# A change to a kernel

A Trainium2 kernel in raw Bass. Each change is traced through the code before it is run; then its result is given, and at the end why.

## The inputs

From the reference program:

~~~python
kernel_name = 'mk_gnn_ffn_d1_gnn_r32_29fac0'
~~~

The reference program's inputs, by name, type and shape:

~~~text
x: float32 [3125, 256]
src: int32 [50000]
dst: int32 [50000]
edge_weight: float32 [50000]
L0_gnn_W: float32 [256, 256]
L0_gnn_b: float32 [256]
L0_ffn_sW1: float32 [256, 256]
L0_ffn_sb1: float32 [256]
L0_ffn_sW2: float32 [256, 128]
L0_ffn_sb2: float32 [128]
L0_ffn_sW3: float32 [128, 256]
L0_ffn_sb3: float32 [256]
L0_ffn_eW1: float32 [4, 256, 128]
L0_ffn_eb1: float32 [4, 128]
L0_ffn_eW2: float32 [4, 128, 64]
L0_ffn_eb2: float32 [4, 64]
L0_ffn_eW3: float32 [4, 64, 256]
L0_ffn_eb3: float32 [4, 256]
L0_ffn_gW: float32 [256, 4]
L0_ffn_gb: float32 [4]
~~~

## The kernel

This version passes the check below. Parts that the changes do not touch are left out, as marked.

~~~python
from collections import namedtuple
from contextlib import ExitStack
import concourse.bass as bass
from concourse import mybir
P = 128
F32 = mybir.dt.float32
I32 = mybir.dt.int32
ALU = mybir.AluOpType
ACT = mybir.ActivationFunctionType
AX_X = mybir.AxisListType.X
LN_EPS = 1e-5
N_NODES, N_EDGES, D = 3125, 50000, 256
KD = D // P
N_TILES = -(-N_NODES // P)
TAIL = N_NODES - (N_TILES - 1) * P
PAIR = 2 * P
# ... lines 17 to 19 left out
COLS = 392
# ... lines 21 to 29 left out
BATCH = 12
QUADS = 3
N_BATCHES = -(-G_CHUNKS // BATCH)
BASES = 4 * N_BATCHES
BELOW = MARGIN
REACH = STEP * (BATCH - 1) + 2 * MARGIN + STEP
RAW_BATCHES = 2
RING = 3
KEEP = 6
ROW_SLOTS = RING * BATCH
WIN = 5
HI = N_TILES
GROUP = 4
BLOCK = 16
STEPS_A, STEPS_B, LOOK = 7, 8, 12
THRESH = STEPS_A * STEPS_B
# ... lines 46 to 52 stand in the diff
REC0 = [sum(LOADED[:v]) for v in range(len(DENSE))]
N_WINDOWS = sum(LOADED)
LAST_PAD = N_NODES - 1 + WIN
CHECK0 = G_NODES // STEP - 5
N_CHECK = N_CHUNKS - CHECK0
assert N_EDGES == N_NODES * P // STEP and max(WINDOWS) < THRESH
def chunk_at(b, pos):
    order = [TRIPLE * g + i for i in range(TRIPLE) for g in range(4)]
    order = [j for j in order if b * BATCH + j < G_CHUNKS]
    return order[pos]
def batch_size(b):
    return min(BATCH, G_CHUNKS - b * BATCH)
def quad(b, i):
    return [(pos, chunk_at(b, pos)) for pos in range(batch_size(b)) if chunk_at(b, pos) % TRIPLE == i]
def batches_of(u):
    lo, hi = u.tile * P, u.tile * P + u.tok
    step = STEP * BATCH
# ... lines 70 to 75 stand in the diff
def block_of(v, g):
    return [(w, t0 // BLOCK) for w, t0, _ in BLOCKS].index((v, g * GROUP // BLOCK))
# ... lines 78 to 88 stand in the diff
        pieces += [("mult", v, h) for h in range(HI)]
    names = ("lin", "turn", "l1a", "l1b", "l1c", "l2", "tgt", "spr", "l3")
    waiting = {"G": list(GATHERED), "D": list(DENSE)}
    open_units, merged = [], []
    def put(engine, at, *item):
        orders[engine].append((at, len(orders[engine]), item))
    def after(item, plus=0.0):
        return done[item] + plus if item in done else 1e9
    def batch_ready(b):
        t = gather[b]
        if b > 0:
            t = max(t, after(("batch", b - 1), 0.9))
# ... lines 101 to 103 left out
    def data_ready(u):
        if u.kind == "G":
            return after(("batch", batches_of(u)[-1]), 0.9)
# ... lines 107 to 110 left out
    def step_ready(name, u):
        q = units.index(u)
        before = units[q - 1] if q else None
        def free(step, plus):
            return after((step, before), plus) if before else 0.0
        return {"lin": lambda: max(after(("merge", u), 0.9) if u.kind == "G" else 0.0, free("lin", 0.8)),
                "turn": lambda: max(after(("lin", u), 3.6), free("tgt", 0.6)),
                "l1a": lambda: max(after(("turn", u), 0.8), free("l2", 1.3)),
                "l1b": lambda: 0.0,
                "l1c": lambda: after(("l1a", u), 1.0),
                "l2": lambda: after(("l1c", u), 1.0),
                "tgt": lambda: after(("l1a", u), 5.0),
                "spr": lambda: max(after(("tgt", u), 0.6), free("l3", 0.8)),
                "l3": lambda: max(after(("spr", u), 1.0), after(("l2", u), 1.9))}[name]()
    def piece_ready(item):
# ... lines 126 to 132 stand in the diff
        if h:
            return 0.0
        t = after(("build", max(k for k, (w, g) in enumerate(GROUPS) if w == v)), 1.0)
        return max(t, after(("lin", DENSE[v - 1]))) if v else t
    def cost(item):
        name = item[0]
        if name in ("batch", "build"):
            return 1.65 if name == "batch" else 1.13
        u = DENSE[item[1]] if name == "mult" else item[1]
        half = u.tok / PAIR
# ... lines 143 to 145 left out
    while batches or pieces or open_units or waiting["G"] or waiting["D"]:
        ready = []
        if batches:
            ready.append((batch_ready(*batches[0]), 0, ("batch",) + batches[0]))
        for rank, (u, left) in enumerate(open_units):
            ready.append((step_ready(left[0], u), 2 + rank, (left[0], u)))
        if len(open_units) < 2:
            for u in [waiting[kind][0] for kind in "DG" if waiting[kind]]:
                ready.append((start_ready(u), 1, ("merge" if u.kind == "G" else "lin", u)))
        if pieces:
            ready.append((piece_ready(pieces[0]), 9, pieces[0]))
        now = max(now, min(r[0] for r in ready))
        _, _, item = min((r for r in ready if r[0] <= now), key=lambda r: (r[1], r[0]))
        name, of = item[0], item[1]
        if name == "batch":
            batches.pop(0)
        elif name in ("build", "mult"):
            pieces.pop(0)
        elif of not in units:
            units.append(of)
            waiting[of.kind].pop(0)
            open_units.append((of, list(names if name == "merge" else names[1:])))
        else:
            left = next(l for u, l in open_units if u == of)
            left.pop(0)
            open_units = [(u, l) for u, l in open_units if l]
        begin, now = now, now + cost(item)
        done[item] = now
        put("pe", begin, *item)
        if name == "batch":
            b = of
            put("dve", max(after(("batch", b - RING), 0.05) if b >= RING else 0.0, begin - 6.0),
                "select", b)
            put("dve", max([begin - 5.0] + ([done[("merge", u)] + 0.05 for u in users_of(b - KEEP)]
                                            if b >= KEEP else [])), "place", b)
            put("act", now + 0.1, "windows", b)
        elif name == "build":
            v, g = GROUPS[of]
            if g * GROUP % BLOCK == 0:
                put("dve", max(0.0, begin - 5.5), "records", block_of(v, g))
# ... lines 186 to 191 stand in the diff
        elif name == "merge":
            put("act", now + 0.1, "sums", of)
        elif name == "lin":
            put("dve", begin - 2.0, "bias", of)
            put("dve", now + 0.1, "residual", of)
            put("act", now + 1.7, "std", of)
            put("dve", now + 2.2, "norm", of)
        elif name == "turn":
            put("act", now + 0.1, "xt", of)
        elif name == "l1a":
            put("dve", begin + 0.5, "route", of)
            put("act", begin + 1.2, "ex", of)
            put("dve", begin + 2.6, "rank", of)
            put("act", now + 0.1, "h1a", of)
            put("act", max(now + 0.2, begin + 3.6), "gex", of)
            put("dve", max(now + 0.3, begin + 4.6), "mix", of)
        elif name == "l1b":
            put("act", max(now + 0.1, done[("l1a", of)] + 0.9), "h1b", of)
        elif name == "l1c":
            put("act", max(now + 0.1, done[("l1a", of)] + 1.5), "h1", of)
        elif name == "l2":
            put("act", now + 0.1, "h2", of)
        elif name == "tgt":
            put("dve", now + 0.1, "turned", of)
        elif name == "spr":
            put("dve", max(now + 0.1, done[("l2", of)] + 1.0), "weigh", of)
        elif name == "l3":
# ... lines 219 to 224 stand in the diff
          ew1, b1, sw2, ew2, b2, sw3, ew3, b3, gate_w, gate_b, out, force_general=False):
    table = nc.dram_tensor("normalised_rows", [N_NODES, D], F32)
    assert len(UNITS) == len(GATHERED) + len(DENSE)
    assert any(unit.tok == PAIR for unit in UNITS[:UNITS.index(DENSE[-1])])
    with ExitStack() as ctx:
        def sb(name, shape, dt=F32):
            return ctx.enter_context(nc.sbuf_tensor(name, shape, dt))
        def bank(name):
# ... lines 233 to 235 left out
        x_sb = sb("x_sb", [P, N_TILES, D])
        xn_all = sb("xn_all", [P, N_TILES, D])
# ... lines 238 to 248 left out
        src_first = sb("src_first", [P, RAW_BATCHES * BATCH], I32)
        src_all = sb("src_all", [P, COLS], I32)
        dst_i = sb("dst_i", [P, COLS], I32)
# ... lines 252 to 254 left out
        w_all = sb("w_all", [P, COLS])
        starts = sb("starts", [P, COLS])
        rel = sb("rel", [P, BASES, TRIPLE])
        posn = sb("posn", [P, N_BATCHES])
        batch_at = sb("batch_at", [P, N_BATCHES])
        in_window = sb("in_window", [P, 1])
        slots = sb("slots", [P, SLOT])
        faults = sb("faults", [P, 8])
        fault = sb("fault", [P, 1])
        worst = sb("worst", [1, 1])
# ... lines 265 to 270 stand in the diff
        rows = sb("rows", [P, ROW_SLOTS, D])
        select = sb("select", [P, RING, BATCH, SLOT])
        windows = sb("windows", [P, KEEP, D])
        place = sb("place", [P, KEEP, REACH])
        records = sb("records", [P, N_WINDOWS + GROUP, 3], I32)
        hi_i = sb("hi_i", [P, N_WINDOWS], I32)
        lo_i = sb("lo_i", [P, N_WINDOWS], I32)
        hi_f = sb("hi_f", [P, N_WINDOWS])
        lo_f = sb("lo_f", [P, N_WINDOWS])
        wn_f = sb("wn_f", [P, N_WINDOWS])
        low_1h = sb("low_1h", [P, RING, GROUP, P])
        high_1h = sb("high_1h", [P, RING, GROUP, HI])
        node_1h = sb("node_1h", [P, RING, GROUP, WIN])
        high_node = sb("high_node", [P, RING, GROUP, HI, WIN])
        dense = sb("dense", [P, HI, max(WINDOWS) * WIN])
# ... lines 286 to 292 stand in the diff
        top_row = sb("top_row", [P, P])
        ones = sb("ones", [P, P])
        before = sb("before", [P, E, E])
        owner = sb("owner", [P, 2, P])
        gnn_wt_sb = sb("gnn_wt_sb", [P, KD, D])
        gnn_b_sb = sb("gnn_b_sb", [P, D])
        sw1_sb = sb("sw1_sb", [P, KD, D])
        ew1_sb = sb("ew1_sb", [P, KD, E, P])
# ... lines 301 to 304 left out
        sw3_sb = sb("sw3_sb", [P, D])
        ew3_sb = sb("ew3_sb", [P, 2, D])
        b3_sb = sb("b3_sb", [P, D])
        gate_w_sb = sb("gate_w_sb", [P, KD, E])
        gate_b_sb = sb("gate_b_sb", [P, E])
        sums = [sb(f"sums{k}", [P, KD, PAIR]) for k in range(2)]
        u = WorkingSet()
        u.x1 = [sb(f"x1_{k}", [P, 2, D]) for k in range(2)]
# ... lines 313 to 316 left out
        u.xn = sb("xn", [P, 2, D])
        u.xt = sb("xt", [P, KD, PAIR])
# ... lines 319 to 335 left out
        u.mix_t = sb("mix_t", [P, PAIR])
        u.h1 = sb("h1", [P, H1, PAIR])
        u.h2 = sb("h2", [P, 3, PAIR])
        u.y = sb("y", [P, 2, D])
# ... lines 340 to 345 left out
        window_ps = bank("window_ps")
# ... lines 347 to 351 left out
        u.hid_ps = [bank(f"hid{k}_ps") for k in range(2)]
# ... lines 353 to 356 left out
        groups = [(4 * g, 4) for g in range(6)] + [(N_TILES - 1, 1)]
        s_x = [sem(f"s_x{g}") for g in range(len(groups))]
# ... lines 359 to 376 left out
        s_normed_v = sem("s_normed_v")
# ... lines 378 to 383 left out
        s_row_normed_v = sem("s_row_normed_v")
# ... lines 385 to 391 left out
        s_smaller_n = sem("s_smaller_n")
        s_counted = sem("s_counted")
        s_begin = sem("s_begin")
# ... lines 395 to 400 left out
        s_table = sem("s_table")
# ... lines 402 to 406 left out
        s_windows = sem("s_windows")
        s_merged = sem("s_merged")
        s_records = [sem(f"s_records{i}") for i in range(len(BLOCKS))]
# ... lines 410 to 423 left out
            "ahead tied tied_before glow gex order rank kept ktotal kinv mix mix_turned mixt "
            "h1a h1b h1 l2 h2 spread mixed end y").split()
        s = {n: sem("ffn_" + n) for n in steps_of_unit}
        s_l1 = [sem(f"s_l1_{k}") for k in range(3)]
        s_held = {n: sem(f"s_held_{n}") for n in ("pool", "pe", "dve")}
        s_gen_rows = [sem(f"s_gen_rows{j}") for j in range(GEN)]
        s_gen_idx = sem("s_gen_idx")
        s_gen_rel = sem("s_gen_rel")
# ... lines 432 to 439 stand in the diff
            return [min(unit.tok - t * P, P) for t in range(unit.T)]
        def stores_of(unit):
            return 1 if unit.tok % P == 0 else 2
        def stores_before(n):
            return sum(stores_of(unit) for unit in UNITS[:n])
        def gathered_before(n):
            return sum(unit.kind == "G" for unit in UNITS[:n])
        def rows_wait(b, i):
            return 16 * sum(len(quad(c, i)) for c in range(b % RING, b + 1, RING))
        @block.sync
        def _(sp):
            sp.dma_start(src_first[:, :], src[:, 0:RAW_BATCHES * BATCH]).then_inc(s_first_src, 16)
            sp.dma_start(dst_i[:, CHECK0:N_CHUNKS - 1], dst[:, CHECK0:N_CHUNKS - 1]).then_inc(s_dense_edges, 16)
            for g, (t0, n) in enumerate(groups):
                if n == 4:
                    sp.dma_start(x_sb[:, t0:t0 + n, :],
                                 x[t0 * P:(t0 + n) * P, :].rearrange("(t p) d -> p t d", p=P)
                                 ).then_inc(s_x[g], 16)
                    if g == 3:
                        sp.dma_start(dst_i[:, 0:CHECK0], dst[:, 0:CHECK0]).then_inc(s_edges, 16)
                else:
                    sp.wait_ge(s_pad, 1)
                    sp.dma_start(x_sb[0:TAIL, t0, :], x[t0 * P:N_NODES, :]).then_inc(s_x[g], 16)
            sp.dma_start(nxt_i[:, 0:N_CHECK - 1], nxt[:, CHECK0:N_CHUNKS - 1]).then_inc(s_nxt, 16)
            sp.dma_start(src_all[:, 0:N_CHUNKS - 1], src).then_inc(s_src, 16)
            sp.dma_start(w_all[:, 0:N_CHUNKS - 1], wgt).then_inc(s_wgt, 16)
            def load(dst_ap, src_ap):
                sp.dma_start(dst_ap, src_ap).then_inc(s_w, 16)
            def load_records(i):
                v, t0, n = BLOCKS[i]
                if t0 == 0:
                    sp.wait_ge(s_begin_i, v + 1)
                with sp.Fori(0, n, GROUP) as t:
                    _, begins = nc.values_load_multi_w_load_instructions(
                        begin_i[0:1, v, bass.ds(t + t0, GROUP)], engines=[sp.engine], min_val=0,
                        max_val=N_EDGES - P, skip_runtime_bounds_check_because=
                        "VectorE takes the minimum with the last begin, and counts are not negative")
                    for k, at in enumerate(begins):
                        sp.dma_start(records[:, bass.ds(t + (REC0[v] + t0 + k), 1), :].rearrange(
                            "p t c -> p (t c)"), rec[bass.ds(at, P), :]).then_inc(s_records[i], 16)
            def load_weights():
                sp.wait_ge(s_pad, 2)
                load(gnn_b_sb[:, :], gnn_b.to_broadcast([P, D]))
# ... lines 483 to 493 left out
                load(b3_sb[0:E + 1, :], b3)
            def store(n):
                unit = UNITS[n]
                sp.wait_ge(s["y"], n + 1)
                whole, at = unit.tok // P, unit.tile * P
                sp.dma_start(out[at:at + whole * P, :].rearrange("(t p) d -> p t d", p=P),
                             u.y[:, 0:whole, :]).then_inc(s_out, 16)
                if whole < unit.T:
# ... lines 502 to 510 stand in the diff
                    stored += 1
            for n in range(stored, len(UNITS)):
                store(n)
            sp.wait_ge(s_out, 16 * stores_before(len(UNITS)))
            for i in range(len(BLOCKS)):
                sp.wait_ge(s_records[i], 16 * BLOCKS[i][2])
        @block.gpsimd
        def _(pool):
            pool.iota(starts[:, :], pattern=[[STEP, COLS]], base=-MARGIN, channel_multiplier=0,
# ... lines 520 to 538 left out
            for b in range(RAW_BATCHES):
                for i in range(QUADS):
                    for pos, j in quad(b, i):
                        c = b * BATCH + j
                        pool.indirect_dma_start(
                            rows[:, b * BATCH + pos, :], None, x[:, :],
# ... lines 545 to 547 left out
            pool.wait_ge(s_table, 16 * len(groups))
            pool.wait_ge(s_flag, 1)
            with pool.If(pool.value_load(flag[0:1, 0:1], min_val=0, max_val=1)):
                for b in range(RAW_BATCHES, N_BATCHES):
                    for i in range(QUADS):
                        slot = b % RING * QUADS + i
                        if b >= RING:
                            pool.wait_ge(s_used[slot], b // RING)
                        for pos, j in quad(b, i):
                            c = b * BATCH + j
                            pool.indirect_dma_start(
                                rows[:, b % RING * BATCH + pos, :], None, table[:, :],
                                bass.IndirectOffsetOnAxis(ap=src_all[:, c:c + 1], axis=0)
# ... lines 561 to 567 stand in the diff
                    for j in range(GEN):
                        pool.indirect_dma_start(
                            rows[:, j, :], None, table[:, :],
                            bass.IndirectOffsetOnAxis(ap=src_now[:, j:j + 1], axis=0)
                        ).then_inc(s_gen_rows[j], 16)
        @block.scalar
        def _(act):
            last_chunk = slice(N_CHUNKS - 1, N_CHUNKS)
            act.wait_ge(s_pad, 1)
            act.dma_start(dst_i[0:TAIL_EDGES, last_chunk], dst_tail).then_inc(s_dense_edges, 16)
            act.dma_start(nxt_i[0:TAIL_EDGES, N_CHECK - 1:N_CHECK], nxt_tail).then_inc(s_nxt, 16)
            act.dma_start(w_all[0:TAIL_EDGES, last_chunk], wgt_tail).then_inc(s_wgt, 16)
            act.dma_start(src_all[0:TAIL_EDGES, last_chunk], src_tail).then_inc(s_src, 16)
# ... lines 581 to 587 stand in the diff
                else:
                    act.dma_start(table[t0 * P:N_NODES, :], xn_all[0:TAIL, t0, :]).then_inc(s_table, 16)
            def normalise_rows(b):
                c = slice(b * BATCH, (b + 1) * BATCH)
                act.wait_ge(s_row_var, b + 1)
# ... lines 593 to 599 stand in the diff
            for g, (t0, n) in enumerate(groups):
                r = P if n == 4 else TAIL
                act.wait_ge(s_var0, g + 1)
                act.activation(std0[0:r, t0:t0 + n], mv0[0:r, t0:t0 + n, 1], ACT.Sqrt,
                               bias=eps[0:r, :]).then_inc(s_std0, 1)
                if g:
                    store_table(g - 1)
                act.wait_ge(s_shift0, g + 1)
                for t in range(t0, t0 + ACT_TILES[g]):
# ... lines 609 to 611 left out
            store_table(len(groups) - 1)
            for b in range(RAW_BATCHES):
                normalise_rows(b)
            def copy_windows(b):
                full = P if batch_size(b) == BATCH else SLOT * len(quad(b, 0))
# ... lines 617 to 619 left out
                act.activation(windows[0:full, b % KEEP, :], window_ps[0:full, 0:D],
                               ACT.Copy).then_inc(s_windows, 1)
# ... lines 622 to 632 left out
            def copy_sums(n):
                unit = UNITS[n]
                if unit.kind == "G":
# ... lines 636 to 664 left out
            def relu1(q, k):
# ... lines 666 to 669 left out
                for m in (2 * k, 2 * k + 1):
                    last = act.activation(u.h1[:, m, 0:tok],
                                          by_half(u.hid_ps[k % 2])[:, m % 2, 0:tok],
                                          ACT.Relu, bias=b1_sb[:, m:m + 1])
                last.then_inc(s[("h1a", "h1b", "h1")[k]], 1)
            def relu2(q):
# ... lines 676 to 679 left out
                act.activation(u.h2[:, 0, 0:tok], u.hid_ps[1][:, 0:tok], ACT.Relu,
                               bias=b2_sb[:, 0:1])
                for k in range(2):
                    last = act.activation(u.h2[:, 1 + k, 0:tok],
                                          by_half(u.hid_ps[0])[:, k, 0:tok],
# ... lines 685 to 687 left out
            with act.If(act.value_load(flag[0:1, 0:1], min_val=0, max_val=1)):
                for name, what in ORDER["act"]:
                    q = UNITS.index(what) if what in UNITS else what
# ... lines 691 to 706 left out
                    else:
                        relu1(q, ("h1a", "h1b", "h1").index(name))
# ... lines 709 to 711 left out
                    copy_turned(q)
                    gates_exp(q)
                    relu1(q, 0)
                    weights_exp(q)
                    relu1(q, 1)
                    relu1(q, 2)
                    relu2(q)
        @block.tensor
# ... lines 720 to 726 stand in the diff
            pe.wait_ge(s_edge, 1)
            pe.matmul(u.tok_ps[:, 0:BASES], top_row[:, :],
                      dst_f[:, 0:BASES * TRIPLE:TRIPLE], start=True, stop=True)
            for g in range(4):
                last = pe.matmul(u.mid_ps[SLOT * g:SLOT * (g + 1), 0:N_BATCHES], top_row[:, 0:SLOT],
                                 dst_f[:, TRIPLE * g:BASES * TRIPLE:BATCH], start=True, stop=True)
            last.then_inc(s_base, 1)
# ... lines 734 to 749 stand in the diff
                    for pos, j in quad(b, i):
                        g = j // TRIPLE
                        final = b * BATCH + j + 1 == G_CHUNKS or i == TRIPLE - 1
                        last = pe.matmul(window_ps[SLOT * g:SLOT * (g + 1), 0:D],
                                         select[:, b % RING, j, :],
                                         rows[:, b % RING * BATCH + pos, :], start=(i == 0), stop=final)
                    last.then_inc(s_used[b % RING * QUADS + i], 1)
            def merge(n):
                unit = UNITS[n]
                mine = batches_of(unit)
                pe.wait_ge(s_windows, mine[-1] + 1)
# ... lines 761 to 764 left out
                for b in mine:
                    full = P if batch_size(b) == BATCH else SLOT * len(quad(b, 0))
                    at = STEP * BATCH * b - BELOW
                    lo, hi = max(lo_node, at), min(lo_node + unit.tok, at + REACH)
                    for k in range(KD):
                        last = pe.matmul(
                            gathered_ps[:, k * PAIR + lo - lo_node:k * PAIR + hi - lo_node],
# ... lines 772 to 787 left out
            def multiply(v, h):
                if h == 0:
                    pe.wait_ge(s_build_copied, sum(w <= v for w, _ in GROUPS))
                    if v:
                        pe.wait_ge(s_copied["D"], v)
                tok = DENSE[v].tok
                for k in range(KD):
                    last = pe.matmul(dense_ps[:, k * PAIR:k * PAIR + tok],
# ... lines 796 to 800 left out
            def linear(q, ready, count):
# ... lines 802 to 804 left out
                pe.wait_ge(ready, count)
                if q:
                    pe.wait_ge(s["x1"], q)
                for t, r in enumerate(rows_of(unit)):
                    for k in range(KD):
                        last = pe.matmul(gathered_ps[0:r, t * D:(t + 1) * D],
# ... lines 811 to 813 left out
            def turn(q):
# ... lines 815 to 817 left out
                for t in range(UNITS[q].T):
                    for k in range(KD):
                        last = pe.transpose(u.mid_ps[:, k * PAIR + t * P:k * PAIR + (t + 1) * P],
# ... lines 821 to 830 left out
            def layer1(q, b):
# ... lines 832 to 836 left out
                for m in (2 * b, 2 * b + 1):
                    for k in range(KD):
                        w = sw1_sb[:, k, m * P:(m + 1) * P] if m < 2 else ew1_sb[:, k, m - 2, :]
                        last = pe.matmul(by_half(u.hid_ps[b % 2])[:, m % 2, 0:tok],
# ... lines 841 to 843 left out
            def layer2(q):
                tok = UNITS[q].tok
                pe.wait_ge(s["h1"], q + 1)
                for k in range(KD):
                    pe.matmul(u.hid_ps[1][:, 0:tok], sw2_sb[:, k, :], u.h1[:, k, 0:tok],
                              start=(k == 0), stop=(k == KD - 1))
                for e in range(E):
                    low = 64 * (e % 2)
                    last = pe.matmul(by_half(u.hid_ps[0])[low:low + 64, e // 2, 0:tok],
# ... lines 853 to 869 left out
            def layer3(q):
                pe.wait_ge(s["mixed"], q + 1)
                for t, r in enumerate(rows_of(UNITS[q])):
                    o = u.tok_ps[0:r, t * D:(t + 1) * D]
                    c = slice(t * P, t * P + r)
                    pe.matmul(o, u.h2[:, 0, c], sw3_sb[:, :], start=True, stop=False)
                    for k in range(2):
                        pe.matmul(o, u.h2[:, 1 + k, c], ew3_sb[:, k, :], start=False, stop=False)
                    last = pe.matmul(o, u.mix_t[:, c], b3_sb[:, :], start=False, stop=True)
                last.then_inc(s["end"], 1)
            with pe.If(pe.value_load(flag[0:1, 0:1], min_val=0, max_val=1)):
                for name, what, *more in ORDER["pe"]:
# ... lines 882 to 887 stand in the diff
                        build_group(q)
                    elif name == "mult":
                        multiply(q, more[0])
                    elif name == "lin":
                        linear(q, s_copied[what.kind], what.i + 1)
                    elif name == "turn":
                        turn(q)
                    elif name == "l1a":
# ... lines 896 to 899 left out
                    elif name == "l1c":
                        layer1(q, 2)
                    elif name == "l2":
                        layer2(q)
                    elif name == "tgt":
                        turn_gates(q)
                    elif name == "spr":
                        spread(q)
# ... lines 908 to 913 stand in the diff
                    pe.sem_inc(s_held["pe"], 1)
                    with pe.Fori(0, N_TILES) as t:
                        step = g * N_TILES + t + 1
                        pe.wait_ge(s_gen_sel, step)
                        for k in range(KD):
                            for j in range(GEN):
                                last = pe.matmul(agg_ps[:, k, 0:P],
                                                 rows[:, j, k * P:(k + 1) * P],
# ... lines 922 to 936 left out
        def _(dve):
# ... lines 938 to 942 left out
            dve.memset(dst_i[:, N_CHUNKS - 1:COLS], LAST_PAD)
            dve.memset(nxt_i[:, N_CHECK - 1:N_CHECK], LAST_PAD)
            dve.memset(src_all[:, N_CHUNKS - 1:COLS], N_NODES - 1)
            dve.memset(w_all[:, N_CHUNKS - 1:COLS], 0.0)
# ... lines 947 to 951 left out
            dve.memset(ones[:, :], 1.0)
# ... lines 953 to 958 left out
            def statistics(g):
                t0, n = groups[g]
# ... lines 961 to 969 left out
            def reciprocals(g):
                t0, n = groups[g]
# ... lines 972 to 978 left out
                for t in range(t0 + ACT_TILES[g], t0 + n):
                    last = dve.tensor_scalar(xn_all[:, t, :], x_sb[:, t, :], mv0[:, t, 0:1],
                                             rstd0[:, t:t + 1], ALU.subtract, ALU.mult)
                if n > ACT_TILES[g]:
                    last.then_inc(s_normed_v, 1)
            def rulers():
                dve.wait_ge(s_const, 3)
                dve.tensor_scalar(steps5[:, :], iota[:, 0:THRESH], float(WIN), None,
                                  ALU.mult).then_inc(s_steps5, 1)
                dve.tensor_scalar(batch_at[:, :], iota[:, 0:N_BATCHES], float(STEP * BATCH), None,
# ... lines 989 to 1002 left out
            def count_smaller(v):
                first = DENSE[v].tile * P
                if v:
                    dve.wait_ge(s_smaller_n, v)
                else:
                    dve.wait_ge(s_dense_edge, 1)
                    dve.wait_ge(s_steps5, 1)
                dve.tensor_scalar(thresholds[:, :], steps5[:, :], float(first), None,
                                  ALU.add).then_inc(s_smaller, 1)
                dve.wait_ge(s_smaller, 2 * v + 1)
                cols = dst_f[:, first // STEP - 4:PADDED]
                banded = bass.AP(cols.tensor, cols.offset,
                                 [list(cols.ap[0]), [STEPS_A * 0 + 5, STEPS_A], [0, STEPS_B], [1, LOOK]])
                limits = thresholds[:, :].rearrange("p (a b) -> p a b", a=STEPS_A).unsqueeze(3)
                dve.tensor_tensor(smaller[:, :, :].rearrange("p (a b) i -> p a b i", a=STEPS_A), banded,
                                  limits.to_broadcast([P, STEPS_A, STEPS_B, LOOK]),
                                  ALU.is_lt).then_inc(s_smaller, 1)
                dve.wait_ge(s_smaller, 2 * v + 2)
                dve.tensor_reduce(smaller_n[:, v, :], smaller[:, :, :], AX_X,
                                  ALU.add).then_inc(s_smaller_n, 1)
            def begin_windows(v):
                first = DENSE[v].tile * P
                skipped = float(P * (first // STEP - 4))
                dve.wait_ge(s_counted, v + 1)
                dve.scalar_tensor_tensor(
# ... lines 1028 to 1034 stand in the diff
                dve.tensor_scalar(begin_i[:, v, :], begin_f[:, v, :], skipped, float(N_EDGES - P),
                                  ALU.add, ALU.min).then_inc(s_begin_i, 1)
            def edge_places():
                dve.wait_ge(s_edge, 1)
                dve.wait_ge(s_base, 1)
                dve.scalar_tensor_tensor(
                    out=rel[:, :, :], in0=dst_f[:, 0:BASES * TRIPLE].rearrange("p (w t) -> p w t", t=TRIPLE),
                    scalar=(SLOT - 1) / 2,
                    in1=u.tok_ps[:, 0:BASES].unsqueeze(2).to_broadcast([P, BASES, TRIPLE]),
# ... lines 1044 to 1073 left out
            def choose_path():
                dve.wait_ge(s_fault_t, 1)
                dve.tensor_reduce(worst[:, :], u.mid_ps[0:1, 0:P], AX_X, ALU.max).then_inc(s_worst, 1)
                dve.wait_ge(s_worst, 1)
                dve.tensor_scalar(flag[:, :], worst[:, :], -1.0e9 if force_general else 0.25, None,
                                  ALU.is_lt).then_inc(s_flag, 1)
            def row_statistics(b):
                c = slice(b * BATCH, (b + 1) * BATCH)
                for i in range(QUADS):
                    dve.wait_ge(s_rows[b * QUADS + i], rows_wait(b, i))
# ... lines 1084 to 1089 stand in the diff
                    last = dve.bn_aggr(row_mv[:, j, :], row_stats[:, j, :])
                last.then_inc(s_row_var, 1)
            def row_shifts(b):
                c = slice(b * BATCH, (b + 1) * BATCH)
                dve.wait_ge(s_row_std, b + 1)
                dve.reciprocal(row_rstd[:, c], row_std[:, c]).then_inc(s_row_rstd, 1)
                dve.wait_ge(s_row_rstd, b + 1)
# ... lines 1097 to 1106 stand in the diff
            count_smaller(0)
            statistics(1)
            reciprocals(0)
            begin_windows(0)
            for g in range(2, len(groups)):
                statistics(g)
                reciprocals(g - 1)
# ... lines 1114 to 1129 stand in the diff
                        dve.wait_ge(s_used[b % RING * QUADS + i], b // RING)
                n = batch_size(b)
                if b == 0:
                    dve.wait_ge(s_wgt, 16 * 2)
                c = slice(b * BATCH, b * BATCH + n)
                chosen = select[:, b % RING, 0:n, :]
                shape = [P, n, SLOT]
                dve.tensor_tensor(chosen, slots[:, :].unsqueeze(1).to_broadcast(shape),
                                  rel[:, :, :].rearrange("p w t -> p (w t)")[:, c].unsqueeze(
# ... lines 1139 to 1149 left out
            def split_records(i):
                v, t0, n = BLOCKS[i]
                c = slice(REC0[v] + t0, REC0[v] + t0 + n)
# ... lines 1153 to 1163 left out
                dve.scalar_tensor_tensor(out=wn_f[:, c], in0=wn_f[:, c], scalar=float(DENSE[v].tile * P),
                                         in1=steps5[:, t0:t0 + n], op0=ALU.subtract,
                                         op1=ALU.subtract).then_inc(s_parts, 1)
            def onehots(k):
                v, g = GROUPS[k]
                n = min(GROUP, WINDOWS[v] - g * GROUP)
                c = slice(REC0[v] + g * GROUP, REC0[v] + g * GROUP + n)
# ... lines 1171 to 1190 left out
            def add_bias(q):
                unit = UNITS[q]
                if q == 0:
                    dve.wait_ge(s_w, 16 * N_LOADS)
                    dve.wait_ge(s_normed, len(groups))
                xq = x_sb[:, unit.tile:unit.tile + unit.T, :]
                dve.tensor_tensor(xq, xq, gnn_b_sb[:, :].unsqueeze(1).to_broadcast([P, unit.T, D]),
# ... lines 1198 to 1307 left out
                unit = UNITS[q]
                if q >= 2:
                    dve.wait_ge(s["lin"], q - 1)
                at = unit.tile * P
                dve.tensor_copy(sums[q % 2][:, :, 0:unit.tok],
                                agg_all[:, :, at:at + unit.tok]).then_inc(s_combined, 1)
            with dve.If(dve.value_load(flag[0:1, 0:1], min_val=0, max_val=1)):
                for name, what in ORDER["dve"]:
# ... lines 1316 to 1321 stand in the diff
                        split_records(q)
                    elif name == "onehot":
                        onehots(q)
                    elif name == "bias":
                        add_bias(q)
                    elif name == "residual":
                        residual(q)
                    elif name == "norm":
# ... lines 1330 to 1332 left out
                    elif name == "rank":
                        rank(q)
                    elif name == "mix":
                        mix(q)
                    elif name == "turned":
                        keep_turned(q)
                    elif name == "weigh":
                        weigh(q)
# ... lines 1341 to 1346 stand in the diff
                dve.memset(agg_all[:, :, :], 0.0).then_inc(s_gen_add, 1)
                with dve.Fori(0, COLS // GEN) as g:
                    dve.wait_ge(s_gen_add, g * N_TILES + 1)
                    c = bass.ds(g * GEN, GEN)
                    dve.tensor_copy(w_now[:, :], w_all[:, c])
                    dve.tensor_copy(rel_now[:, :], dst_f[:, c]).then_inc(s_gen_rel, 1)
                    dve.tensor_copy(src_now[:, :], src_all[:, c]).then_inc(s_gen_idx, 1)
                    with dve.Fori(0, N_TILES) as t:
# ... lines 1355 to 1369 left out
                dve.wait_ge(s_gen_add, (COLS // GEN) * N_TILES + 1)
# ... lines 1371 to 1381 left out
def kernel(x, src, dst, edge_weight, L0_gnn_W, L0_gnn_b, L0_ffn_sW1, L0_ffn_sb1, L0_ffn_sW2,
# ... lines 1383 to 1398 left out
    ew3 = np.asarray(L0_ffn_eW3).reshape(2, P, D).transpose(1, 0, 2)
# ... lines 1400 to 1416 left out
    out = nc.dram_tensor("out", (N_NODES, D), F32, kind="ExternalOutput").ap()
    build(nc, *args, out)
    return run_bass_kernel_spmd(nc, [arrays], core_ids=[0]).results[0]["out"]
~~~

## The check

Each version is built for the chip and then run in the instruction-level simulator with its race detector on. The run must end, and the outputs must be finite and agree with the reference within bounds. A version can fail by a data race, a semaphore race, a deadlock, NaN or inf, wrong values, a read of memory that it has not written, or a refusal by the build. The simulator fills memory that was never written with NaN and refuses most reads of bytes that still belong to an earlier tile.

## Change 1, to the kernel above

~~~diff
--- before.py
+++ after.py
@@ -46,7 +46,8 @@
 PADDED = 408
 FAR = 1.0e6
 Unit = namedtuple("Unit", "kind i tile T tok")
-GATHERED = [Unit("G", 0, 0, 1, P)] + [Unit("G", i, 2 * i - 1, 2, PAIR) for i in range(1, 10)]
+GATHERED = [Unit("G", 0, 0, 1, P)] + [Unit("G", i, 2 * i - 1, 2, PAIR) for i in range(1, 9)]
+GATHERED += [Unit("G", 9, 17, 1, P), Unit("G", 10, 18, 1, P)]
 DENSE = [Unit("D", 0, 19, 2, PAIR), Unit("D", 1, 21, 2, PAIR), Unit("D", 2, 23, 2, P + TAIL)]
 WINDOWS = [-(-u.tok // WIN) for u in DENSE]
 LOADED = [-(-n // GROUP) * GROUP for n in WINDOWS]
@@ -70,6 +71,7 @@
     return [b for b in range(N_BATCHES) if step * b - BELOW < hi and step * b - BELOW + REACH > lo]
 def users_of(b):
     return [u for u in GATHERED if b in batches_of(u)]
+COUNT_AT = 5
 GROUPS = [(v, g) for v in range(len(DENSE)) for g in range(-(-WINDOWS[v] // GROUP))]
 BLOCKS = [(v, t0, min(BLOCK, LOADED[v] - t0)) for v in range(len(DENSE))
           for t0 in range(0, LOADED[v], BLOCK)]
@@ -78,11 +80,12 @@
 def schedule():
     orders = {n: [] for n in ("pe", "act", "dve")}
     done, units = {}, []
-    now, clock, gather = 34.0, 3.4, {}
+    now, clock, gather = 40.0, 37.0, {}
     batches = [(b,) for b in range(N_BATCHES)]
     for b, i in [(b, i) for b in range(N_BATCHES) for i in range(QUADS)]:
-        clock += 1.25 * len(quad(b, i))
-        gather[b] = clock + 3.0 if b >= RAW_BATCHES else 37.0 + 5.0 * b
+        if b >= RAW_BATCHES:
+            clock += 1.3 * len(quad(b, i))
+        gather[b] = clock + 2.8 if b >= RAW_BATCHES else 44.0 + 3.0 * b
     pieces = []
     for v in range(len(DENSE)):
         pieces += [("build", k) for k, (w, g) in enumerate(GROUPS) if w == v]
@@ -126,7 +129,7 @@
         if item[0] == "build":
             k = item[1]
             v, g = GROUPS[k]
-            t = 24.0 + 0.75 * (REC0[v] + g // 4 * BLOCK + BLOCK)
+            t = 32.0 + 0.75 * (REC0[v] + g // 4 * BLOCK + BLOCK)
             t = max(t, after(("build", k - 1), 1.6)) if k else t
             return max(t, after(("mult", v - 1, HI - 1))) if v and g == 0 else t
         _, v, h = item
@@ -186,6 +189,11 @@
             put("dve", max(after(("build", of - RING), 0.05) if of >= RING else 0.0, begin - 4.0),
                 "onehot", of)
             put("act", now + 0.1, "built", of)
+            if of == COUNT_AT:
+                for w in range(1, len(DENSE)):
+                    put("dve", begin - 3.9, "count", w)
+                    put("pe", now, "counted", w)
+                    put("dve", now + 0.1, "begin", w)
         elif name == "mult":
             if item[2] == HI - 1:
                 put("act", now + 0.1, "sums", DENSE[of])
@@ -219,6 +227,8 @@
             put("dve", now + 0.1, "finish", of)
     return {e: [item for _, _, item in sorted(o, key=lambda r: r[:2])] for e, o in orders.items()}, units
 ORDER, UNITS = schedule()
+STAGES = [item[0] for item in ORDER["pe"]]
+COUNTED_BEHIND = STAGES[:STAGES.index("counted")].count("batch")
 class WorkingSet:
     pass
 def build(nc, x, src, src_tail, dst, dst_tail, nxt, nxt_tail, wgt, wgt_tail, rec, gnn_wt, gnn_b, sw1,
@@ -265,6 +275,7 @@
         flag = sb("flag", [1, 1], I32)
         steps5 = sb("steps5", [P, THRESH])
         thresholds = sb("thresholds", [P, THRESH])
+        smaller = sb("smaller", [P, THRESH, LOOK])
         smaller_n = sb("smaller_n", [P, len(DENSE), THRESH])
         begin_f = sb("begin_f", [P, len(DENSE), THRESH])
         begin_i = sb("begin_i", [P, len(DENSE), THRESH], I32)
@@ -286,7 +297,6 @@
         dense_flat = dense[:, :, :].rearrange("p h n -> p (h n)")
         away, crowded = dense_flat[:, 0:COLS], dense_flat[:, COLS:COLS + N_CHECK]
         falling = dense_flat[:, COLS + N_CHECK:COLS + 2 * N_CHECK]
-        smaller = dense_flat[:, 2 * COLS:2 * COLS + THRESH * LOOK].rearrange("p (n i) -> p n i", i=LOOK)
         ident = sb("ident", [P, P])
         iota = sb("iota", [P, REACH])
         part = sb("part", [P, 1])
@@ -432,8 +442,8 @@
         s_gen_sel = sem("s_gen_sel")
         s_gen_sum = sem("s_gen_sum")
         s_gen_add = sem("s_gen_add")
-        ACT_TILES = (3, 3, 3, 3, 3, 3, 1)
-        ACT_ROWS = 8
+        ACT_TILES = (3, 3, 4, 4, 4, 4, 1)
+        ACT_ROWS = (12, 8)
         N_LOADS = 13
         block = ctx.enter_context(nc.Block())
         def rows_of(unit):
@@ -502,9 +512,11 @@
                     sp.dma_start(out[N_NODES - TAIL:N_NODES, :],
                                  u.y[0:TAIL, whole, :]).then_inc(s_out, 16)
             load_records(0)
+            load_records(1)
+            sp.wait_ge(s_table, 16 * len(groups))
             load_weights()
             stored = 0
-            for i in range(1, len(BLOCKS)):
+            for i in range(2, len(BLOCKS)):
                 load_records(i)
                 if i in (4, 7, 8, 9):
                     store(stored)
@@ -561,7 +573,7 @@
                             ).then_inc(s_rows[slot], 16)
             with pool.Else():
                 pool.wait_ge(s_row_normed, RAW_BATCHES)
-                pool.wait_ge(s_row_normed_v, RAW_BATCHES)
+                pool.wait_ge(s_row_normed_v, 1)
                 with pool.Fori(0, COLS // GEN) as g:
                     pool.wait_ge(s_gen_idx, g + 1)
                     pool.sem_inc(s_held["pool"], 1)
@@ -581,7 +593,7 @@
             def store_table(g):
                 t0, n = groups[g]
                 act.wait_ge(s_normed, g + 1)
-                act.wait_ge(s_normed_v, min(g + 1, 6))
+                act.wait_ge(s_normed_v, min(g + 1, 2))
                 if n == 4:
                     act.dma_start(table[t0 * P:(t0 + n) * P, :].rearrange("(t p) d -> p t d", p=P),
                                   xn_all[:, t0:t0 + n, :]).then_inc(s_table, 16)
@@ -593,7 +605,7 @@
                 act.activation(row_std[:, c], row_mv[:, c, 1], ACT.Sqrt,
                                bias=eps[:, :]).then_inc(s_row_std, 1)
                 act.wait_ge(s_row_shift, b + 1)
-                for j in range(b * BATCH, b * BATCH + ACT_ROWS):
+                for j in range(b * BATCH, b * BATCH + ACT_ROWS[b]):
                     last = act.activation(rows[:, j, :], rows[:, j, :], ACT.Identity,
                                           bias=row_shift[:, j:j + 1], scale=row_rstd[:, j:j + 1])
                 last.then_inc(s_row_normed, 1)
@@ -720,7 +732,7 @@
         def _(pe):
             def count(v):
                 pe.wait_ge(s_smaller_n, v + 1)
-                pe.matmul(u.hid_ps[v % 2][:, v * THRESH:(v + 1) * THRESH], ones[:, :],
+                pe.matmul(window_ps[:, D + v * THRESH:D + (v + 1) * THRESH], ones[:, :],
                           smaller_n[:, v, :], start=True, stop=True).then_inc(s_counted, 1)
             pe.wait_ge(s_pad, 2)
             count(0)
@@ -734,16 +746,19 @@
             pe.wait_ge(s_const, 7)
             pe.wait_ge(s_fault, 1)
             pe.transpose(u.mid_ps[0:1, 0:P], fault[:, :], ident[:, :]).then_inc(s_fault_t, 1)
-            for v in range(1, len(DENSE)):
-                count(v)
             pe.wait_ge(s_flag, 1)
             def select_batch(b):
                 pe.wait_ge(s_select, b + 1)
                 if b:
                     pe.wait_ge(s_windows, b)
+                if b == 0:
+                    pe.wait_ge(s_begin, 1)
+                if b == COUNTED_BEHIND:
+                    pe.wait_ge(s_begin, len(DENSE))
                 if b < RAW_BATCHES:
                     pe.wait_ge(s_row_normed, b + 1)
-                    pe.wait_ge(s_row_normed_v, b + 1)
+                    if ACT_ROWS[b] < BATCH:
+                        pe.wait_ge(s_row_normed_v, 1)
                 for i in range(QUADS):
                     pe.wait_ge(s_rows[b % RING * QUADS + i], rows_wait(b, i))
                 for i in range(QUADS):
@@ -882,6 +897,9 @@
                     q = UNITS.index(what) if what in UNITS else what
                     if name == "batch":
                         select_batch(q)
+                    elif name == "counted":
+                        pe.wait_ge(s_windows, COUNTED_BEHIND)
+                        count(q)
                     elif name == "merge":
                         merge(q)
                     elif name == "build":
@@ -908,6 +926,8 @@
                     else:
                         layer3(q)
             with pe.Else():
+                for v in range(1, len(DENSE)):
+                    count(v)
                 with pe.Fori(0, COLS // GEN) as g:
                     for j in range(GEN):
                         pe.wait_ge(s_gen_rows[j], 16 * (g + 1))
@@ -1028,7 +1048,7 @@
                     out=begin_f[:, v, :].rearrange("p (a b) -> p a b", a=STEPS_A),
                     in0=iota[:, 0:STEPS_A].unsqueeze(2).to_broadcast([P, STEPS_A, STEPS_B]),
                     scalar=float(P * 5),
-                    in1=u.hid_ps[v % 2][:, v * THRESH:(v + 1) * THRESH].rearrange(
+                    in1=window_ps[:, D + v * THRESH:D + (v + 1) * THRESH].rearrange(
                         "p (a b) -> p a b", a=STEPS_A),
                     op0=ALU.mult, op1=ALU.add).then_inc(s_begin, 1)
                 dve.wait_ge(s_begin, v + 1)
@@ -1084,6 +1104,8 @@
                     for pos, _ in quad(b, i):
                         j = b * BATCH + pos
                         last = dve.bn_stats(row_stats[:, j, :], rows[:, j, :])
+                    if b == 0 and i == 0:
+                        choose_path()
                 last.then_inc(s_row_stats, 1)
                 dve.wait_ge(s_row_stats, b + 1)
                 for j in range(b * BATCH, (b + 1) * BATCH):
@@ -1097,10 +1119,11 @@
                 dve.scalar_tensor_tensor(out=row_shift[:, c], in0=row_mv[:, c, 0], scalar=-1.0,
                                          in1=row_rstd[:, c], op0=ALU.mult,
                                          op1=ALU.mult).then_inc(s_row_shift, 1)
-                for j in range(b * BATCH + ACT_ROWS, (b + 1) * BATCH):
+                for j in range(b * BATCH + ACT_ROWS[b], (b + 1) * BATCH):
                     last = dve.tensor_scalar(rows[:, j, :], rows[:, j, :], row_mv[:, j, 0:1],
                                              row_rstd[:, j:j + 1], ALU.subtract, ALU.mult)
-                last.then_inc(s_row_normed_v, 1)
+                if ACT_ROWS[b] < BATCH:
+                    last.then_inc(s_row_normed_v, 1)
             rulers()
             dense_edge_floats()
             statistics(0)
@@ -1114,16 +1137,9 @@
             edge_floats()
             reciprocals(len(groups) - 1)
             edge_places()
-            row_statistics(0)
-            choose_path()
-            row_shifts(0)
-            for b in range(1, RAW_BATCHES):
+            for b in range(RAW_BATCHES):
                 row_statistics(b)
                 row_shifts(b)
-            for v in range(1, len(DENSE)):
-                count_smaller(v)
-            for v in range(1, len(DENSE)):
-                begin_windows(v)
             def selectors(b):
                 if b >= RING:
                     for i in range(QUADS):
@@ -1316,6 +1332,10 @@
                     q = UNITS.index(what) if what in UNITS else what
                     if name == "select":
                         selectors(q)
+                    elif name == "count":
+                        count_smaller(q)
+                    elif name == "begin":
+                        begin_windows(q)
                     elif name == "place":
                         placement(q)
                     elif name == "records":
@@ -1341,6 +1361,9 @@
                     else:
                         finish(q)
             with dve.Else():
+                for v in range(1, len(DENSE)):
+                    count_smaller(v)
+                    begin_windows(v)
                 dve.wait_ge(s_src, 16 * 2)
                 dve.wait_ge(s_wgt, 16 * 2)
                 dve.wait_ge(s_table, 16 * len(groups))
~~~

### Trace

1. The hunks in order.
   - Units: G9 (tiles 17 and 18) becomes two one-tile units, G9 and G10.
   - `COUNT_AT = 5`. New time constants in `schedule()`.
   - Items "count" (dve), "counted" (pe) and "begin" (dve) are put at build 5.
   - `COUNTED_BEHIND` counts the batches that stand before the first "counted".
   - `smaller` leaves its alias in `dense` for its own buffer.
   - `ACT_TILES` and `ACT_ROWS` change, touching `s_normed_v` and `s_row_normed_v`.
   - SP loads records block 1 and waits on `s_table` before the weights.
   - `count(v)` writes `window_ps` columns from D instead of `hid_ps[v % 2]`, and `begin_windows` reads there.
   - PE gains waits on `s_begin` and `s_windows`.
   - The two later counts move into the flag branches.
   - `choose_path` moves inside `row_statistics(0)`.

2. Units. G8 has tile 15, so tiles 15 and 16; the new units take 17 and 18, and D0 starts at 19. Nothing overlaps or is missed. A unit with T = 1 already exists as G0, and `rows_of` and `stores_of` give one row block and one store for tok 128. `s_out` is counted from `UNITS`. Closed by those functions.

3. `s_normed_v`. Its increment stands under `if n > ACT_TILES[g]`. Groups 0 to 5 have n = 4; only g = 0 and g = 1 have 3, so there are two increments. Group 6 has n = 1 and ACT_TILES 1. `store_table` waits for `min(g + 1, 2)`: 1, 2, 2 and so on. It can be met, and it covers every DVE-written tile.

4. `s_row_normed_v`. With `ACT_ROWS = (12, 8)`, batch 0 leaves DVE no rows, and the guard stops an increment on an unassigned `last`. Batch 1 has DVE rows 20 to 23 and one increment. PE waits for 1 at b = 1 only, and Pool's Else waits for 1. ACT scales rows 0 to 11 after `s_row_shift`, which follows `s_row_rstd` on DVE, so both scale and shift are ready. Closed.

5. `choose_path` after quad 0 of batch 0. It waits `s_fault_t`, which PE raises after the fault transpose. That transpose needs `s_fault`, whose producer lines are left out; the call's place still follows `edge_places()`. PE waits for nothing from row statistics before the transpose. The earlier flag lets Pool start batch 2, whose rows are slots 24 to 35, disjoint from batches 0 and 1. `last` is still the final bn_stats. No cycle appears.

6. SP. Window counts are 52, 52 and 37, loaded as 52, 52 and 40, so blocks are 4 + 4 + 3 = 11. Blocks 0 and 1 both belong to v = 0 and need only `s_begin_i` 1. The table stores do not depend on the weights, so the `s_table` wait can be met. Block 4 waits for `s_begin_i` 2, raised at build 5, while builds of v = 0 need blocks 0 to 3 only. Does a store before a later block hang? The first is store(0) after block 4. Block 5 is estimated at 32 + 0.75·(52 + 32) = 95, while batch 0 is gathered at 44 and unit 0 follows it closely. No hang shows.

7. `smaller` is now [128, 56, 12] fp32, 2688 B per partition. DVE writes it before its own reduce, with `s_smaller` waits between. `thresholds` is rewritten for v only after `s_smaller_n` reaches v. The total SBUF space cannot be formed; the growth is small.

8. Bank `window_ps`. Columns run to 256 + 3·56 = 424, within 512 fp32. Window matmuls use columns 0 to 255 of the same bank. The Trainium skill's PSUM page states that PE writing and VectorE or ScalarE reading one bank × quadrant at once is a collision, even at disjoint columns. So every pair needs order.
   - count(0) and begin(0) against batch 0: PE waits `s_begin` 1. Closed.
   - ACT window copies against count(1): PE waits `s_windows` COUNTED_BEHIND, and that many batches precede. Closed.
   - begin(1) and begin(2) against the next batch: `b == COUNTED_BEHIND` waits `s_begin` 3. Closed.
   - begin(0) against count(1): DVE issues count 1 after begin(0)'s final step, which waited `s_begin` 1, so `s_smaller_n` 2 follows that read. Closed.

9. Is begin(1) ordered against count(2)? The loop puts, for w = 1 and then w = 2, `put("dve", begin - 3.9, "count", w)` and `put("dve", now + 0.1, "begin", w)`. The list is sorted by `r[:2]`, time and then insertion number. Both counts have time begin − 3.9 and both begins have now + 0.1. The DVE order is therefore count 1, count 2, ..., begin 1, begin 2.
   On PE, counted 1 and counted 2 share time `now` and stand one after the other. count(1) waits `s_smaller_n` 2 and raises `s_counted` to 2. count(2) waits `s_smaller_n` 3, which DVE raised in count 2, before begin 1 even starts. Its other wait, `s_windows`, is already met.
   begin 1 waits `s_counted` 2 only, then reads `window_ps[:, 312:368]` on all partitions. count(2) writes `window_ps[:, 368:424]` on all partitions, needing nothing from begin 1. No semaphore places either one before the other.
   Both become ready once count(1) finishes, so overlap is likely. Before the change v = 1 read `hid_ps[1]` while v = 2 wrote `hid_ps[0]`, different banks.

10. The Else branch on DVE runs count, begin, count, begin; begin(1)'s read is finished by its `s_begin` wait before `s_smaller_n` 3. It is ordered, but the drawn inputs are expected on the If branch.

11. Accumulation bits: count's `start=True` clears the bank's bits between batches, when no window group is open, and the next batch restarts with `start=(i == 0)`. Values stay right.

12. Weighing. Units, semaphore counts, SP order and the flag move close. The open place is step 9: PE's second count writes the bank that DVE's begin 1 reads, with no order between them. The columns are disjoint, so only bank-level checking exposes it, and the check counts a PSUM bank conflict as a race. The forecast is a data race in `window_ps`.

Verdict before the run: it fails with a data race (chance of passing: 32 in 100).

### Result

The version failed with a data race.

~~~text
PsumBankConflict: PSUM bank conflict (core 0): DVE READ(window_ps) and the earlier PE WRITE(window_ps) both use PSUM bank 0, partitions 0-31, and nothing orders them: the earlier instruction is PE instruction #87 and engine DVE is only synchronized with PE instructions through #86.
Prior Instruction I-3085 :  PE Matmult wait:S[s_smaller_n]>=3 out=[dt.float32@window_ps_set+368:[[512, 128], [1, 56]]] in=[dt.float32@smaller_n_set+112:[[168, 128], [1, 56]], dt.float32@ones_set:[[128, 128], [1, 128]]] start_tensor_calc=True stop_tensor_calc=True tile_size=(128, 128) tile_position=(0, 0)  update:S[s_counted]++1
Current Instruction I-5801 : DVE TensorScalarPtr wait:S[s_counted]>=2 out=[dt.float32@begin_f_set+56:[[168, 128], [1, 56]]] in=[dt.float32@iota_set:[[152, 128], [1, 7], [0, 8]], 640, dt.float32@window_ps_set+312:[[512, 128], [1, 56]]] op0=AluOpType.mult reverse0=False op1=AluOpType.add reverse1=False apply_transpose=False is_tensor_scalar_addr=False is_scalar_tensor_tensor=True is_tensor_tensor_scan=False negate_second_output=False  update:S[s_begin]++1
~~~

## Trying a fix

Step 9 found it: I-3085 is PE's count(2), writing `window_ps` from column 368 after `s_smaller_n` 3; I-5801 is DVE's begin 1, reading from 312 after `s_counted` 2. PE must wait for `s_begin` v before count(v); a higher `s_counted` wait would deadlock the Else branch.

~~~diff
--- before.py
+++ after.py
@@ -733,4 +733,6 @@
             def count(v):
                 pe.wait_ge(s_smaller_n, v + 1)
+                if v:
+                    pe.wait_ge(s_begin, v)
                 pe.matmul(window_ps[:, D + v * THRESH:D + (v + 1) * THRESH], ones[:, :],
                           smaller_n[:, v, :], start=True, stop=True).then_inc(s_counted, 1)
~~~

Count(2) now follows the read in begin 1, and begin 2 still follows count(2) through `s_counted` 3. Begin 1 needs only count(1), so neither branch gains a cycle from these steps. The risk is a DVE item sorted before begin 1 that needs PE work after count(2); the schedule times make that unlikely. No buffer or increment is added. A later fault that the conflict hid remains possible, but a pass is likelier. Chance of passing: 80 in 100.

The patched version passed the check.

The run confirms that count(2) is now ordered behind the bank read of begin 1 and that the If branch finishes; the patched version was not run on a chip. The patch cures the fault. For v = 1 the new wait adds no order. What it gives up is any overlap of count(2), and of the PE work behind it, with that read. Sorting DVE's items as count 1, begin 1, count 2, begin 2, as in Else, would also order them.

## Why change 1 failed

Two engines may not access one PSUM bank in the same 32-partition quadrant without an order between them, even at disjoint columns. The message states the rule, and so does the Trainium skill's PSUM page, which reports wrong read data and an error status when the two accesses coincide, so the kernel can also go wrong on a chip. Before the change, `hid_ps[v % 2]` kept these two counts in different banks.

The trace in hindsight. Step 9 decided it: it derived the DVE order count 1, count 2, begin 1, begin 2 and found begin 1 held by `s_counted` 2 alone, and the message bears it out. Recounted, the numbers of step 8 (424 columns) and step 6 (52, 52, 37 windows and 11 blocks) hold. Step 5 rested on a left-out producer of `s_fault`, and step 6 on estimated times for the stores; the failing run settles that the conflict was reported first, and the patched version, which keeps both changes, ran to its end. Step 10's Else order was safe in the failing version, and the patch leaves it as it was.

To carry over. When per-item matmul results move from separate PSUM banks into columns of one bank, check for each access to that bank by another engine that every matmul into the bank in the same 32-partition quadrant is ordered either before the access or after it, in the sorted order in which each engine really issues the items.
